# A change to a kernel

A Trainium2 kernel in Tile for eight cores. Each change is traced through the code before it is run; then its result is given, and at the end why.

## The kernel

This version passes the check below.

~~~python
import numpy as np
import concourse.bass as bass
import concourse.tile as tile
from concourse import mybir
ACT = mybir.ActivationFunctionType
ALU = mybir.AluOpType
F32 = mybir.dt.float32
BF16 = mybir.dt.bfloat16
F16 = mybir.dt.float16
_ALL8 = ("core_a", "core_b", "hbm")
S, D, I, E = 2048, 256, 176, 8
NT = S // 128
NCH = 4
EI = E * I
NB = EI // 128
GROUPS = [list(range(8))]
SCALE = 1.0 / float(np.sqrt(128.0))
EPS = 1e-5
def input_shard_spec():
    return {
        "L0_attn_wq_codes": (None, _ALL8), "L0_attn_wq_scales": (None, _ALL8), "L0_attn_bq": (_ALL8,),
        "L0_attn_wk_codes": (None, _ALL8), "L0_attn_wk_scales": (None, _ALL8), "L0_attn_bk": (_ALL8,),
        "L0_attn_wv_codes": (None, _ALL8), "L0_attn_wv_scales": (None, _ALL8), "L0_attn_bv": (_ALL8,),
        "L0_attn_wo_codes": (_ALL8, None), "L0_attn_wo_scales": (_ALL8, None),
    }
def kernel(tc: tile.TileContext, ins: dict, outs: list) -> None:
    nc = tc.nc
    out = outs[0]
    g = {k[3:]: v for k, v in ins.items()}
    x = g["attn_x"]
    pid = nc.sync.partition_id()
    from contextlib import ExitStack
    with ExitStack() as ctx:
        const = ctx.enter_context(tc.sbuf_pool(name="const", bufs=1))
        work = ctx.enter_context(tc.sbuf_pool(name="work", bufs=2))
        ppool = ctx.enter_context(tc.sbuf_pool(name="ppool", bufs=2))
        small = ctx.enter_context(tc.sbuf_pool(name="small", bufs=4))
        ps_s = ctx.enter_context(tc.psum_pool(name="ps_s", bufs=2))
        ps_o = ctx.enter_context(tc.psum_pool(name="ps_o", bufs=2))
        ps_m = ctx.enter_context(tc.psum_pool(name="ps_m", bufs=2))
        x_sb = const.tile([128, NT, D], BF16, name="x_sb")
        xv = x[0].rearrange("(p j) d -> p j d", j=NT)
        for q in range(4):
            (nc.sync if q % 2 == 0 else nc.scalar).dma_start(out=x_sb[:, 4 * q:4 * q + 4, :], in_=xv[:, 4 * q:4 * q + 4, :])
        ident_np = np.eye(128, dtype=np.float32)
        ident_f = const.tile([128, 128], F32, name="ident_f")
        nc.gpsimd.dma_start(out=ident_f[:], in_=nc.inline_tensor(ident_np, name="ident_c")[:, :])
        ident = const.tile([128, 128], F16, name="ident")
        nc.vector.tensor_copy(ident[:], ident_f[:])
        W = {}
        for n in ("wq", "wk", "wv", "wo"):
            codes = const.tile([128, 2, 256], BF16, name=f"{n}_codes_sb")
            scl = const.tile([128, 2, 256], BF16, name=f"{n}_scl_sb")
            nc.gpsimd.dma_start(out=codes[:], in_=g[f"attn_{n}_codes"].rearrange("(k p) f -> p k f", p=128))
            sc = g[f"attn_{n}_scales"]
            for b in range(4):
                nc.gpsimd.dma_start(out=scl[32 * b:32 * b + 32, :, :],
                                    in_=sc.rearrange("(k b) f -> b k f", b=4)[b:b + 1].broadcast_to([32, 2, 256]))
            w = const.tile([128, 2, 256], BF16, name=f"{n}_sb")
            nc.gpsimd.tensor_tensor(w[:], codes[:], scl[:], ALU.mult)
            W[n] = w
        bias = {}
        for n in ("bq", "bk", "bv"):
            t = const.tile([128, 2], BF16, name=f"{n}_raw")
            nc.gpsimd.dma_start(out=t[:], in_=g[f"attn_{n}"].rearrange("(h p) -> p h", p=128))
            t32 = const.tile([128, 2], F32, name=f"{n}_f")
            nc.gpsimd.tensor_copy(t32[:], t[:])
            bias[n] = t32
        bo_sb = const.tile([128, D], BF16, name="bo_sb")
        nc.gpsimd.dma_start(out=bo_sb[:], in_=g["attn_bo"].rearrange("(o d) -> o d", o=1).broadcast_to([128, D]))
        wr = const.tile([128, 2, E], BF16, name="wr")
        nc.gpsimd.dma_start(out=wr[:], in_=g["ffn_Wr"].rearrange("(k p) e -> p k e", p=128))
        wg = const.tile([128, 2, EI], BF16, name="wg")
        wu = const.tile([128, 2, EI], BF16, name="wu")
        for t, n in ((wg, "ffn_Wg"), (wu, "ffn_Wu")):
            for k in range(2):
                nc.gpsimd.dma_start(out=t[:, k, :].rearrange("p (e i) -> p e i", e=E),
                                    in_=g[n][:, 128 * k:128 * k + 128, :].rearrange("e p i -> p e i"))
        wd = const.tile([128, NB, D], BF16, name="wd")
        nc.gpsimd.dma_start(out=wd[:], in_=g["ffn_Wd"].rearrange("e i d -> (e i) d").rearrange("(b p) d -> p b d", p=128))
        x_own = const.tile([64, NCH, D], BF16, name="x_own")
        xo = x[0][bass.ds(pid * 256, 256), :].rearrange("(p c j) d -> j p c d", c=NCH, j=4)
        for jj in range(4):
            nc.sync.dma_start(out=x_own[16 * jj:16 * jj + 16, :, :], in_=xo[jj])
        sel_np = np.zeros((128, 112), np.float32)
        for p in range(128):
            sel_np[p, 48 + p % 16] = 1.0
        sel_f = const.tile([128, 112], F32, name="sel_f")
        nc.gpsimd.dma_start(out=sel_f[:], in_=nc.inline_tensor(sel_np, name="sel_c")[:, :])
        sel = const.tile([128, 112], F16, name="sel")
        nc.vector.tensor_copy(sel[:], sel_f[:])
        esel_np = np.zeros((E, EI), np.float32)
        for e in range(E):
            esel_np[e, e * I:(e + 1) * I] = 0.5
        esel_f = const.tile([E, EI], F32, name="esel_f")
        nc.gpsimd.dma_start(out=esel_f[:], in_=nc.inline_tensor(esel_np, name="esel_c")[:, :])
        esel = const.tile([E, EI], F16, name="esel")
        nc.vector.tensor_copy(esel[:], esel_f[:])
        ones = const.tile([128, 128], F16, name="ones")
        nc.vector.memset(ones[:], 1.0)
        mhalf = const.tile([128, 4], F32, name="mhalf")
        nc.vector.memset(mhalf[:], -0.5)
        def rstd_of(dst, var, n):
            nc.vector.tensor_scalar(dst, var, EPS, None, ALU.add)
            nc.gpsimd.tensor_tensor(dst, dst, mhalf[:dst.shape[0], :n], ALU.pow)
        xnT = const.tile([128, 2, S], F16, name="xnT")
        for q in range(4):
            st = small.tile([128, 4, 6], F32, name="st", tag="st")
            mv = small.tile([128, 4, 2], F32, name="mv", tag="mv")
            rs = small.tile([128, 4], F32, name="rs", tag="rs")
            for jj in range(4):
                nc.vector.bn_stats(st[:, jj, :], x_sb[:, 4 * q + jj, :])
                nc.vector.bn_aggr(mv[:, jj, :], st[:, jj, :])
            rstd_of(rs[:], mv[:, :, 1], 4)
            xn = work.tile([128, 4, D], F16, name="xn", tag="xn")
            for jj in range(4):
                nc.vector.tensor_scalar(xn[:, jj, :], x_sb[:, 4 * q + jj, :], mv[:, jj, 0:1], rs[:, jj:jj + 1], ALU.subtract, ALU.mult)
            tp = ps_m.tile([128, 2, 512], F16, name="tp", tag="m")
            for k in range(2):
                for jj in range(4):
                    nc.tensor.transpose(tp[:, k, 128 * jj:128 * jj + 128], xn[:, jj, 128 * k:128 * k + 128], ident[:])
            nc.scalar.copy(xnT[:, :, 512 * q:512 * q + 512], tp[:])
        qT = const.tile([128, 2, S], F16, name="qT")
        kT = const.tile([128, 2, S], F16, name="kT")
        v = const.tile([128, NT, 256], F16, name="v")
        def proj(dst, w, b, h, c, eng):
            ps = ps_m.tile([128, 512], F32, name="pj", tag="m")
            for k in range(2):
                nc.tensor.matmul(ps[:], lhsT=W[w][:, k, 128 * h:128 * h + 128], rhs=xnT[:, k, 512 * c:512 * c + 512], start=k == 0, stop=k == 1)
            if eng == "v":
                nc.vector.tensor_scalar(dst[:, h, 512 * c:512 * c + 512], ps[:], bias[b][:, h:h + 1], None, ALU.add)
            else:
                nc.scalar.activation(dst[:, h, 512 * c:512 * c + 512], ps[:], ACT.Identity, bias=bias[b][:, h:h + 1])
        def vproj(j2):
            ps = ps_m.tile([128, 2, 256], F32, name="pv", tag="m")
            for jj in range(2):
                for k in range(2):
                    j = 2 * j2 + jj
                    nc.tensor.matmul(ps[:, jj, :], lhsT=xnT[:, k, 128 * j:128 * j + 128], rhs=W["wv"][:, k, :], start=k == 0, stop=k == 1)
            nc.scalar.copy(v[:, 2 * j2:2 * j2 + 2, :], ps[:])
        bvr = const.tile([128, 2, 128], BF16, name="bvr")
        for h in range(2):
            nc.vector.tensor_scalar(bvr[:, h, :], ones[:], bias["bv"][:, h:h + 1], None, ALU.mult)
        bias_o = const.tile([128, D], F32, name="bias_o")
        def mk_bias_o():
            ps = ps_m.tile([128, 512], F32, name="bo", tag="m")
            for h in range(2):
                nc.tensor.matmul(ps[:, :D], lhsT=bvr[:, h, :], rhs=W["wo"][:, h, :], start=h == 0, stop=h == 1)
            nc.vector.scalar_tensor_tensor(bias_o[:], bo_sb[:], 0.125, ps[:, :D], ALU.mult, ALU.add)
        def attn(c, h):
            P = ppool.tile([128, NT, 512], F16, name="P", tag="P")
            po = ps_o.tile([128, 512], F32, name="po", tag="o")
            acc = work.tile([128, 2, 512], F16, name="acc", tag="acc")
            NG = NT // 2
            def qk(gi):
                s = ps_s.tile([128, 2, 512], F32, name="s", tag="s")
                for i in range(2):
                    kb = 2 * gi + i
                    nc.tensor.matmul(s[:, i, :], lhsT=kT[:, h, 128 * kb:128 * kb + 128], rhs=qT[:, h, 512 * c:512 * c + 512], start=True, stop=True)
                nc.scalar.activation(P[:, 2 * gi:2 * gi + 2, :], s[:], ACT.Exp, scale=SCALE)
            def pv(gi):
                for i in range(2):
                    kb = 2 * gi + i
                    nc.tensor.matmul(po[:], lhsT=v[:, kb, 128 * h:128 * h + 128], rhs=P[:, kb, :], start=kb == 0, stop=kb == NT - 1)
                if gi == 1:
                    nc.vector.tensor_tensor(acc[:], P[:, 0:2, :], P[:, 2:4, :], ALU.add)
                elif gi > 1:
                    nc.vector.tensor_tensor(acc[:], acc[:], P[:, 2 * gi:2 * gi + 2, :], ALU.add)
            qk(0)
            for gi in range(1, NG):
                qk(gi)
                pv(gi - 1)
            pv(NG - 1)
            accf = work.tile([128, 512], F16, name="accf", tag="accf")
            nc.vector.tensor_tensor(accf[:], acc[:, 0, :], acc[:, 1, :], ALU.add)
            oT = work.tile([128, 512], F16, name="oT", tag=f"oT{h}")
            nc.vector.tensor_scalar(oT[:], po[:], 1.0 / 256.0, None, ALU.mult)
            lp = ps_m.tile([128, 512], F32, name="lp", tag="m")
            for t in range(4):
                nc.tensor.matmul(lp[:, t:t + 1], lhsT=accf[:, 128 * t:128 * t + 128], rhs=ones[:, 0:1], start=True, stop=True)
            r = small.tile([128, 4], F32, name="r", tag=f"r{h}")
            l256 = small.tile([128, 4], F32, name="l256", tag=f"l{h}")
            nc.vector.tensor_scalar(l256[:], lp[:, 0:4], 1.0 / 256.0, None, ALU.mult)
            nc.vector.reciprocal(r[:], l256[:])
            return oT, r
        def outproj(c, o):
            part = work.tile([128, 4, D], F16, name="part", tag="part")
            for t in range(4):
                ps = ps_m.tile([128, 2, 256], F32, name="op", tag="m")
                for h in range(2):
                    nc.tensor.matmul(ps[:, h, :], lhsT=o[h][0][:, 128 * t:128 * t + 128], rhs=W["wo"][:, h, :], start=True, stop=True)
                tmp = work.tile([128, D], F32, name="tmp", tag="optmp")
                nc.vector.scalar_tensor_tensor(tmp[:], ps[:, 0, :], o[0][1][:, t:t + 1], bias_o[:], ALU.mult, ALU.add)
                nc.vector.scalar_tensor_tensor(part[:, t, :], ps[:, 1, :], o[1][1][:, t:t + 1], tmp[:], ALU.mult, ALU.add)
            recv = work.tile([128, 4, D], F16, name="recv", tag="recv")
            with tc.collective(replica_groups=GROUPS, shared_outs=[recv[:]], sems=1) as cc:
                (rsem,) = cc.sems
                inc = cc.remote_dma_broadcast_einops(
                    recv[:].rearrange("p j d -> p (j d)"), part[:].rearrange("p j d -> p (j d)"),
                    remote_sem=rsem, rearrange="R (S p) f -> S (R p) f")
                cc.wait_inc(rsem, inc, acquire=[recv[:]])
            return recv
        def norm_stats(src, n):
            st = small.tile([128, 6], F32, name="st2", tag="st2")
            mv = small.tile([128, 2], F32, name="mv2", tag="mv2")
            rs = small.tile([128, 1], F32, name="rs2", tag="rs2")
            nc.vector.bn_stats(st[:n, :], src)
            nc.vector.bn_aggr(mv[:n, :], st[:n, :])
            rstd_of(rs[:n, :], mv[:n, 1:2], 1)
            return mv, rs
        def post(c, recv):
            n = 64
            pa = ps_m.tile([128, 512], F32, name="pa", tag="m")
            for jj in range(4):
                nc.tensor.matmul(pa[:n, :D], lhsT=sel[:, 48 - 16 * jj:48 - 16 * jj + n], rhs=recv[:, jj, :], start=jj == 0, stop=jj == 3)
            mv, rs = norm_stats(pa[:n, :D], n)
            x1 = work.tile([64, D], F32, name="x1", tag="x1")
            nc.vector.tensor_scalar(x1[:], pa[:n, :D], mv[:n, 0:1], rs[:n, :], ALU.subtract, ALU.mult)
            nc.vector.tensor_tensor(x1[:], x1[:], x_own[:, c, :], ALU.add)
            mv, rs = norm_stats(x1[:], n)
            xn2 = work.tile([64, D], F16, name="xn2", tag="xn2")
            nc.vector.tensor_scalar(xn2[:], x1[:], mv[:n, 0:1], rs[:n, :], ALU.subtract, ALU.mult)
            tp = ps_m.tile([128, 2, n], F16, name="tp2", tag="m")
            for k in range(2):
                nc.tensor.transpose(tp[:, k, :], xn2[:, 128 * k:128 * k + 128], ident[:n, :n])
            xT = work.tile([128, 2, n], F16, name="xT", tag="xT")
            nc.vector.tensor_copy(xT[:], tp[:])
            pr = ps_m.tile([128, 512], F32, name="pr", tag="m")
            for k in range(2):
                nc.tensor.matmul(pr[:n, :E], lhsT=xT[:, k, :], rhs=wr[:, k, :], start=k == 0, stop=k == 1)
            lg = small.tile([64, E], F32, name="lg", tag="lg")
            nc.vector.tensor_copy(lg[:], pr[:n, :E])
            m8 = small.tile([64, 8], F32, name="m8", tag="m8")
            nc.vector.max(m8[:], lg[:])
            nm = small.tile([64, 1], F32, name="nm", tag="nm")
            nc.vector.tensor_scalar(nm[:], m8[:, 0:1], -1.0, None, ALU.mult)
            ex = small.tile([64, E], F32, name="ex", tag="ex")
            nc.scalar.activation(ex[:], lg[:], ACT.Exp, bias=nm[:])
            nc.vector.memset(m8[:, 2:8], 3.0e38)
            rep = small.tile([64, E], F32, name="rep", tag="rep")
            nc.vector.match_replace(rep[:], m8[:], lg[:], -3.0e38)
            comb = small.tile([64, E], F32, name="comb", tag="comb")
            sm = small.tile([64, 1], F32, name="sm", tag="sm")
            nc.vector.scalar_tensor_tensor(comb[:], rep[:], -3.0e38, ex[:], ALU.is_le, ALU.mult, accum_out=sm[:])
            rc = small.tile([64, 1], F32, name="rc", tag="rc")
            nc.vector.reciprocal(rc[:], sm[:])
            cmb = small.tile([64, E], F16, name="cmb", tag="cmb")
            nc.vector.tensor_scalar(cmb[:], comb[:], rc[:], None, ALU.mult)
            tpc = ps_m.tile([128, n], F16, name="tpc", tag="m")
            nc.tensor.transpose(tpc[:E, :], cmb[:], ident[:n, :n])
            cT = small.tile([E, n], F16, name="cT", tag="cT")
            nc.vector.tensor_copy(cT[:], tpc[:E, :])
            h = work.tile([128, NB, n], BF16, name="h", tag="h")
            for b0, b1 in ((0, 6), (6, 11)):
                nb = b1 - b0
                gu = ps_s.tile([128, 2, 512], F32, name="gu", tag="s")
                pc = ps_m.tile([128, 512], F32, name="pc", tag="m")
                for i, w in ((0, wg), (1, wu)):
                    for b in range(b0, b1):
                        for k in range(2):
                            nc.tensor.matmul(gu[:, i, (b - b0) * n:(b - b0 + 1) * n], lhsT=w[:, k, 128 * b:128 * b + 128], rhs=xT[:, k, :], start=k == 0, stop=k == 1)
                for b in range(b0, b1):
                    nc.tensor.matmul(pc[:, (b - b0) * n:(b - b0 + 1) * n], lhsT=esel[:, 128 * b:128 * b + 128], rhs=cT[:], start=True, stop=True)
                th = work.tile([128, 6 * n], BF16, name="th", tag="th")
                nc.scalar.activation(th[:, :nb * n], gu[:, 0, :nb * n], ACT.Tanh, scale=0.5)
                t1 = work.tile([128, 6 * n], F32, name="t1", tag="t1")
                nc.vector.scalar_tensor_tensor(t1[:, :nb * n], th[:, :nb * n], 1.0, gu[:, 0, :nb * n], ALU.add, ALU.mult)
                nc.vector.tensor_tensor(t1[:, :nb * n], t1[:, :nb * n], gu[:, 1, :nb * n], ALU.mult)
                nc.vector.tensor_tensor(h[:, b0:b1, :], t1[:, :nb * n].rearrange("p (b n) -> p b n", n=n), pc[:, :nb * n].rearrange("p (b n) -> p b n", n=n), ALU.mult)
            py = ps_m.tile([128, 512], F32, name="py", tag="m")
            for b in range(NB):
                nc.tensor.matmul(py[:n, :D], lhsT=h[:, b, :], rhs=wd[:, b, :], start=b == 0, stop=b == NB - 1)
            mv, rs = norm_stats(py[:n, :D], n)
            y = work.tile([64, D], F32, name="y", tag="y")
            nc.vector.tensor_scalar(y[:], py[:n, :D], mv[:n, 0:1], rs[:n, :], ALU.subtract, ALU.mult)
            ob = work.tile([64, D], BF16, name="ob", tag="ob")
            nc.vector.tensor_tensor(ob[:], y[:], x1[:], ALU.add)
            every = work.tile([64, 8, D], BF16, name="every", tag="every")
            with tc.collective(replica_groups=GROUPS, shared_outs=[every[:]], sems=1) as cc:
                (rsem,) = cc.sems
                inc = cc.remote_dma_broadcast_einops(every[:], ob[:], remote_sem=rsem, repeat="R p f -> S p R f")
                cc.wait_inc(rsem, inc, acquire=[every[:]])
            ov = out[0].rearrange("(r p c j) d -> c j p r d", r=8, c=NCH, j=4)
            for jj in range(4):
                nc.sync.dma_start(out=ov[c, jj], in_=every[16 * jj:16 * jj + 16, :, :])
        for c in range(4):
            proj(kT, "wk", "bk", 0, c, "s")
        proj(qT, "wq", "bq", 0, 0, "v")
        for j2 in range(8):
            vproj(j2)
        mk_bias_o()
        o0 = attn(0, 0)
        for c in range(4):
            proj(kT, "wk", "bk", 1, c, "v")
        proj(qT, "wq", "bq", 1, 0, "v")
        o1 = attn(0, 1)
        for c in range(1, 4):
            for h in range(2):
                proj(qT, "wq", "bq", h, c, "v")
        recv = outproj(0, (o0, o1))
        for c in range(1, 4):
            o = (attn(c, 0), attn(c, 1))
            post(c - 1, recv)
            recv = outproj(c, o)
        post(3, recv)
~~~

## The check

Each version is built for the chip and then run in the instruction-level simulator with its race detector on. The run must end, and the outputs must be finite and agree with the reference within bounds. A version can fail by a data race, a semaphore race, a deadlock, NaN or inf, wrong values, a read of memory that it has not written, or a refusal by the build. The simulator fills memory that was never written with NaN and refuses most reads of bytes that still belong to an earlier tile. Tile gives a tile its slot at its first write; tiles of one tag take their slots in the order in which the code first writes them, while other ready work may be reordered; a deadlock over slots is found when the kernel is built. The race detector takes semaphore waits and drains, with what follows from them, as order. Queue order serves between TensorE's matmuls and transposes, except in the row-tile case below; on another engine it does not order a compute instruction's write after an earlier compute instruction's read, whatever the distance. It also counts as data races, when nothing orders them, two engines on one PSUM bank and 32-partition quadrant, reads included; two matmuls from different row tiles of one tiling mode into one bank and quadrant; and two Pool instructions in which different Q7 cores both read or both write the same 16 partitions, the cores being counted from each operand's start partition. A wait on an engine's compute instruction covers its earlier compute instructions. Most reads of SBUF or PSUM bytes last written under another tensor's name are refused, padding included.

## Change 1, to the kernel above

~~~diff
--- before.py
+++ after.py
@@ -1,3 +1,4 @@
+from contextlib import ExitStack
 import numpy as np
 import concourse.bass as bass
 import concourse.tile as tile
@@ -9,8 +10,8 @@
 F16 = mybir.dt.float16
 _ALL8 = ("core_a", "core_b", "hbm")
 S, D, I, E = 2048, 256, 176, 8
+NCH = 4
 NT = S // 128
-NCH = 4
 EI = E * I
 NB = EI // 128
 GROUPS = [list(range(8))]
@@ -25,11 +26,10 @@
     }
 def kernel(tc: tile.TileContext, ins: dict, outs: list) -> None:
     nc = tc.nc
-    out = outs[0]
+    out = outs[0][0]
     g = {k[3:]: v for k, v in ins.items()}
-    x = g["attn_x"]
+    x = g["attn_x"][0]
     pid = nc.sync.partition_id()
-    from contextlib import ExitStack
     with ExitStack() as ctx:
         const = ctx.enter_context(tc.sbuf_pool(name="const", bufs=1))
         work = ctx.enter_context(tc.sbuf_pool(name="work", bufs=2))
@@ -38,99 +38,109 @@
         ps_s = ctx.enter_context(tc.psum_pool(name="ps_s", bufs=2))
         ps_o = ctx.enter_context(tc.psum_pool(name="ps_o", bufs=2))
         ps_m = ctx.enter_context(tc.psum_pool(name="ps_m", bufs=2))
+        ctx.enter_context(tc.manual_schedule())
         x_sb = const.tile([128, NT, D], BF16, name="x_sb")
-        xv = x[0].rearrange("(p j) d -> p j d", j=NT)
-        for q in range(4):
-            (nc.sync if q % 2 == 0 else nc.scalar).dma_start(out=x_sb[:, 4 * q:4 * q + 4, :], in_=xv[:, 4 * q:4 * q + 4, :])
-        ident_np = np.eye(128, dtype=np.float32)
-        ident_f = const.tile([128, 128], F32, name="ident_f")
-        nc.gpsimd.dma_start(out=ident_f[:], in_=nc.inline_tensor(ident_np, name="ident_c")[:, :])
+        xv = x.rearrange("(c p j) d -> c p j d", c=NCH, j=4)
+        for q in range(NCH):
+            (nc.sync if q % 2 == 0 else nc.scalar).dma_start(out=x_sb[:, 4 * q:4 * q + 4, :], in_=xv[q])
         ident = const.tile([128, 128], F16, name="ident")
-        nc.vector.tensor_copy(ident[:], ident_f[:])
+        nc.gpsimd.memset(ident[:], 0.0)
+        nc.gpsimd.affine_select(out=ident[:], in_=ident[:], compare_op=ALU.not_equal, fill=1.0, base=0,
+                                pattern=[[-1, 128]], channel_multiplier=1)
         W = {}
-        for n in ("wq", "wk", "wv", "wo"):
+        def load_w(n, dq):
             codes = const.tile([128, 2, 256], BF16, name=f"{n}_codes_sb")
             scl = const.tile([128, 2, 256], BF16, name=f"{n}_scl_sb")
-            nc.gpsimd.dma_start(out=codes[:], in_=g[f"attn_{n}_codes"].rearrange("(k p) f -> p k f", p=128))
-            sc = g[f"attn_{n}_scales"]
+            dq.dma_start(out=codes[:], in_=g[f"attn_{n}_codes"].rearrange("(k p) f -> p k f", p=128))
+            sc = g[f"attn_{n}_scales"].rearrange("(k b) f -> b k f", b=4)
             for b in range(4):
-                nc.gpsimd.dma_start(out=scl[32 * b:32 * b + 32, :, :],
-                                    in_=sc.rearrange("(k b) f -> b k f", b=4)[b:b + 1].broadcast_to([32, 2, 256]))
-            w = const.tile([128, 2, 256], BF16, name=f"{n}_sb")
-            nc.gpsimd.tensor_tensor(w[:], codes[:], scl[:], ALU.mult)
+                dq.dma_start(out=scl[32 * b:32 * b + 32, :, :], in_=sc[b:b + 1].broadcast_to([32, 2, 256]))
+            W[n] = (const.tile([128, 2, 256], BF16, name=f"{n}_sb"), codes, scl)
+        def dequant(n, eng):
+            w, codes, scl = W[n]
+            eng.tensor_tensor(w[:], codes[:], scl[:], ALU.mult)
             W[n] = w
         bias = {}
-        for n in ("bq", "bk", "bv"):
+        def load_b(n, dq):
             t = const.tile([128, 2], BF16, name=f"{n}_raw")
-            nc.gpsimd.dma_start(out=t[:], in_=g[f"attn_{n}"].rearrange("(h p) -> p h", p=128))
-            t32 = const.tile([128, 2], F32, name=f"{n}_f")
-            nc.gpsimd.tensor_copy(t32[:], t[:])
-            bias[n] = t32
+            dq.dma_start(out=t[:], in_=g[f"attn_{n}"].rearrange("(h p) -> p h", p=128))
+            bias[n] = (const.tile([128, 2], F32, name=f"{n}_f"), t)
+        load_w("wk", nc.sync)
+        load_w("wq", nc.scalar)
+        load_b("bk", nc.sync)
+        load_b("bq", nc.sync)
+        load_w("wv", nc.sync)
+        load_w("wo", nc.sync)
+        load_b("bv", nc.sync)
         bo_sb = const.tile([128, D], BF16, name="bo_sb")
-        nc.gpsimd.dma_start(out=bo_sb[:], in_=g["attn_bo"].rearrange("(o d) -> o d", o=1).broadcast_to([128, D]))
+        nc.sync.dma_start(out=bo_sb[:], in_=g["attn_bo"].rearrange("(o d) -> o d", o=1).broadcast_to([128, D]))
+        x_own = const.tile([64, NCH, D], BF16, name="x_own")
+        xo = x[bass.ds(pid * 64, 2048 - 64 * 7), :]
+        nc.sync.dma_start(out=x_own[:], in_=bass.AP(tensor=xo.tensor, offset=xo.offset, ap=[[D, 64], [512 * D, NCH], [1, D]]) if False else
+                          x.rearrange("(c r m) d -> r m c d", c=NCH, r=8)[bass.ds(pid, 1)][0])
         wr = const.tile([128, 2, E], BF16, name="wr")
-        nc.gpsimd.dma_start(out=wr[:], in_=g["ffn_Wr"].rearrange("(k p) e -> p k e", p=128))
+        nc.sync.dma_start(out=wr[:], in_=g["ffn_Wr"].rearrange("(k p) e -> p k e", p=128))
         wg = const.tile([128, 2, EI], BF16, name="wg")
         wu = const.tile([128, 2, EI], BF16, name="wu")
         for t, n in ((wg, "ffn_Wg"), (wu, "ffn_Wu")):
             for k in range(2):
-                nc.gpsimd.dma_start(out=t[:, k, :].rearrange("p (e i) -> p e i", e=E),
-                                    in_=g[n][:, 128 * k:128 * k + 128, :].rearrange("e p i -> p e i"))
+                nc.sync.dma_start(out=t[:, k, :].rearrange("p (e i) -> p e i", e=E),
+                                  in_=g[n][:, 128 * k:128 * k + 128, :].rearrange("e p i -> p e i"))
         wd = const.tile([128, NB, D], BF16, name="wd")
-        nc.gpsimd.dma_start(out=wd[:], in_=g["ffn_Wd"].rearrange("e i d -> (e i) d").rearrange("(b p) d -> p b d", p=128))
-        x_own = const.tile([64, NCH, D], BF16, name="x_own")
-        xo = x[0][bass.ds(pid * 256, 256), :].rearrange("(p c j) d -> j p c d", c=NCH, j=4)
-        for jj in range(4):
-            nc.sync.dma_start(out=x_own[16 * jj:16 * jj + 16, :, :], in_=xo[jj])
-        sel_np = np.zeros((128, 112), np.float32)
+        nc.sync.dma_start(out=wd[:], in_=g["ffn_Wd"].rearrange("e i d -> (e i) d").rearrange("(b p) d -> p b d", p=128))
+        sel_np = np.zeros((128, 67), np.float16)
         for p in range(128):
-            sel_np[p, 48 + p % 16] = 1.0
-        sel_f = const.tile([128, 112], F32, name="sel_f")
-        nc.gpsimd.dma_start(out=sel_f[:], in_=nc.inline_tensor(sel_np, name="sel_c")[:, :])
-        sel = const.tile([128, 112], F16, name="sel")
-        nc.vector.tensor_copy(sel[:], sel_f[:])
-        esel_np = np.zeros((E, EI), np.float32)
+            sel_np[p, 4 * (p % 16) + 3] = 1.0
+        sel = const.tile([128, 67], F16, name="sel")
+        nc.sync.dma_start(out=sel[:], in_=nc.inline_tensor(sel_np, name="sel_c")[:, :])
+        esel_np = np.zeros((E, EI), np.float16)
         for e in range(E):
             esel_np[e, e * I:(e + 1) * I] = 0.5
-        esel_f = const.tile([E, EI], F32, name="esel_f")
-        nc.gpsimd.dma_start(out=esel_f[:], in_=nc.inline_tensor(esel_np, name="esel_c")[:, :])
         esel = const.tile([E, EI], F16, name="esel")
-        nc.vector.tensor_copy(esel[:], esel_f[:])
+        nc.sync.dma_start(out=esel[:], in_=nc.inline_tensor(esel_np, name="esel_c")[:, :])
         ones = const.tile([128, 128], F16, name="ones")
-        nc.vector.memset(ones[:], 1.0)
+        nc.gpsimd.memset(ones[:], 1.0)
         mhalf = const.tile([128, 4], F32, name="mhalf")
-        nc.vector.memset(mhalf[:], -0.5)
-        def rstd_of(dst, var, n):
-            nc.vector.tensor_scalar(dst, var, EPS, None, ALU.add)
-            nc.gpsimd.tensor_tensor(dst, dst, mhalf[:dst.shape[0], :n], ALU.pow)
+        nc.gpsimd.memset(mhalf[:], -0.5)
         xnT = const.tile([128, 2, S], F16, name="xnT")
-        for q in range(4):
+        qT = const.tile([128, 2, S], F16, name="qT")
+        kT = const.tile([128, 2, S], F16, name="kT")
+        v = const.tile([128, NT, 256], F16, name="v")
+        xns = {}
+        def ln1(q):
             st = small.tile([128, 4, 6], F32, name="st", tag="st")
             mv = small.tile([128, 4, 2], F32, name="mv", tag="mv")
             rs = small.tile([128, 4], F32, name="rs", tag="rs")
             for jj in range(4):
                 nc.vector.bn_stats(st[:, jj, :], x_sb[:, 4 * q + jj, :])
+            for jj in range(4):
                 nc.vector.bn_aggr(mv[:, jj, :], st[:, jj, :])
-            rstd_of(rs[:], mv[:, :, 1], 4)
+            nc.vector.tensor_scalar(rs[:], mv[:, :, 1], EPS, None, ALU.add)
+            nc.gpsimd.tensor_tensor(rs[:], rs[:], mhalf[:], ALU.pow)
             xn = work.tile([128, 4, D], F16, name="xn", tag="xn")
-            for jj in range(4):
-                nc.vector.tensor_scalar(xn[:, jj, :], x_sb[:, 4 * q + jj, :], mv[:, jj, 0:1], rs[:, jj:jj + 1], ALU.subtract, ALU.mult)
+            xns[q] = xn
+            return lambda: [nc.vector.tensor_scalar(xn[:, jj, :], x_sb[:, 4 * q + jj, :], mv[:, jj, 0:1], rs[:, jj:jj + 1], ALU.subtract, ALU.mult)
+                            for jj in range(4)]
+        def transp(q):
+            xn = xns[q]
             tp = ps_m.tile([128, 2, 512], F16, name="tp", tag="m")
             for k in range(2):
                 for jj in range(4):
                     nc.tensor.transpose(tp[:, k, 128 * jj:128 * jj + 128], xn[:, jj, 128 * k:128 * k + 128], ident[:])
             nc.scalar.copy(xnT[:, :, 512 * q:512 * q + 512], tp[:])
-        qT = const.tile([128, 2, S], F16, name="qT")
-        kT = const.tile([128, 2, S], F16, name="kT")
-        v = const.tile([128, NT, 256], F16, name="v")
-        def proj(dst, w, b, h, c, eng):
+        def proj(dst, w, b, h, c, eng="v"):
             ps = ps_m.tile([128, 512], F32, name="pj", tag="m")
             for k in range(2):
                 nc.tensor.matmul(ps[:], lhsT=W[w][:, k, 128 * h:128 * h + 128], rhs=xnT[:, k, 512 * c:512 * c + 512], start=k == 0, stop=k == 1)
+            d = dst[:, h, 512 * c:512 * c + 512]
             if eng == "v":
-                nc.vector.tensor_scalar(dst[:, h, 512 * c:512 * c + 512], ps[:], bias[b][:, h:h + 1], None, ALU.add)
+                nc.vector.tensor_scalar(d, ps[:], bias[b][:, h:h + 1], None, ALU.add)
             else:
-                nc.scalar.activation(dst[:, h, 512 * c:512 * c + 512], ps[:], ACT.Identity, bias=bias[b][:, h:h + 1])
+                nc.scalar.activation(d, ps[:], ACT.Identity, bias=bias[b][:, h:h + 1])
+        def kproj(h, c, eng="v"):
+            proj(kT, "wk", "bk", h, c, eng)
+        def qproj(h, c, eng="v"):
+            proj(qT, "wq", "bq", h, c, eng)
         def vproj(j2):
             ps = ps_m.tile([128, 2, 256], F32, name="pv", tag="m")
             for jj in range(2):
@@ -138,93 +148,132 @@
                     j = 2 * j2 + jj
                     nc.tensor.matmul(ps[:, jj, :], lhsT=xnT[:, k, 128 * j:128 * j + 128], rhs=W["wv"][:, k, :], start=k == 0, stop=k == 1)
             nc.scalar.copy(v[:, 2 * j2:2 * j2 + 2, :], ps[:])
-        bvr = const.tile([128, 2, 128], BF16, name="bvr")
-        for h in range(2):
-            nc.vector.tensor_scalar(bvr[:, h, :], ones[:], bias["bv"][:, h:h + 1], None, ALU.mult)
         bias_o = const.tile([128, D], F32, name="bias_o")
         def mk_bias_o():
+            nc.gpsimd.tensor_copy(bias["bv"][0][:], bias["bv"][1][:])
+            bvr = const.tile([128, 2, 128], BF16, name="bvr")
+            for h in range(2):
+                nc.vector.tensor_scalar(bvr[:, h, :], ones[:], bias["bv"][0][:, h:h + 1], None, ALU.mult)
             ps = ps_m.tile([128, 512], F32, name="bo", tag="m")
             for h in range(2):
                 nc.tensor.matmul(ps[:, :D], lhsT=bvr[:, h, :], rhs=W["wo"][:, h, :], start=h == 0, stop=h == 1)
             nc.vector.scalar_tensor_tensor(bias_o[:], bo_sb[:], 0.125, ps[:, :D], ALU.mult, ALU.add)
-        def attn(c, h):
-            P = ppool.tile([128, NT, 512], F16, name="P", tag="P")
-            po = ps_o.tile([128, 512], F32, name="po", tag="o")
-            acc = work.tile([128, 2, 512], F16, name="acc", tag="acc")
-            NG = NT // 2
-            def qk(gi):
-                s = ps_s.tile([128, 2, 512], F32, name="s", tag="s")
-                for i in range(2):
-                    kb = 2 * gi + i
-                    nc.tensor.matmul(s[:, i, :], lhsT=kT[:, h, 128 * kb:128 * kb + 128], rhs=qT[:, h, 512 * c:512 * c + 512], start=True, stop=True)
-                nc.scalar.activation(P[:, 2 * gi:2 * gi + 2, :], s[:], ACT.Exp, scale=SCALE)
-            def pv(gi):
-                for i in range(2):
-                    kb = 2 * gi + i
-                    nc.tensor.matmul(po[:], lhsT=v[:, kb, 128 * h:128 * h + 128], rhs=P[:, kb, :], start=kb == 0, stop=kb == NT - 1)
-                if gi == 1:
-                    nc.vector.tensor_tensor(acc[:], P[:, 0:2, :], P[:, 2:4, :], ALU.add)
-                elif gi > 1:
-                    nc.vector.tensor_tensor(acc[:], acc[:], P[:, 2 * gi:2 * gi + 2, :], ALU.add)
-            qk(0)
-            for gi in range(1, NG):
-                qk(gi)
-                pv(gi - 1)
-            pv(NG - 1)
-            accf = work.tile([128, 512], F16, name="accf", tag="accf")
-            nc.vector.tensor_tensor(accf[:], acc[:, 0, :], acc[:, 1, :], ALU.add)
-            oT = work.tile([128, 512], F16, name="oT", tag=f"oT{h}")
-            nc.vector.tensor_scalar(oT[:], po[:], 1.0 / 256.0, None, ALU.mult)
+        seg = {}
+        def qk(step):
+            s_i, gi = divmod(step, 8)
+            c, h = divmod(s_i, 2)
+            if gi == 0:
+                seg[s_i] = dict(
+                    P=ppool.tile([128, NT, 512], F16, name="P", tag="P"),
+                    po=ps_o.tile([128, 512], F32, name="po", tag="o"),
+                    acc=work.tile([128, 2, 512], F16, name="acc", tag="acc"),
+                    accp=work.tile([128, 2, 512], F16, name="accp", tag="accp"))
+            P = seg[s_i]["P"]
+            s = ps_s.tile([128, 2, 512], F32, name="s", tag="s")
+            for i in range(2):
+                kb = 2 * gi + i
+                nc.tensor.matmul(s[:, i, :], lhsT=kT[:, h, 128 * kb:128 * kb + 128], rhs=qT[:, h, 512 * c:512 * c + 512], start=True, stop=True)
+            nc.scalar.activation(P[:, 2 * gi:2 * gi + 2, :], s[:], ACT.Exp, scale=SCALE)
+        def pv(step):
+            s_i, gi = divmod(step, 8)
+            c, h = divmod(s_i, 2)
+            sg = seg[s_i]
+            P, po = sg["P"], sg["po"]
+            for i in range(2):
+                kb = 2 * gi + i
+                nc.tensor.matmul(po[:], lhsT=v[:, kb, 128 * h:128 * h + 128], rhs=P[:, kb, :], start=kb == 0, stop=kb == NT - 1)
+            pg = lambda a: P[:, 2 * a:2 * a + 2, :]
+            acc, accp = sg["acc"], sg["accp"]
+            if gi == 2:
+                nc.gpsimd.tensor_tensor(accp[:], pg(1), pg(2), ALU.add)
+            elif gi == 4:
+                nc.gpsimd.tensor_tensor(accp[:], accp[:], pg(4), ALU.add)
+            elif gi == 3:
+                nc.vector.tensor_tensor(acc[:], pg(0), pg(3), ALU.add)
+            elif gi in (5, 6, 7):
+                nc.vector.tensor_tensor(acc[:], acc[:], pg(gi), ALU.add)
+                if gi == 6:
+                    nc.vector.tensor_tensor(acc[:], acc[:], accp[:], ALU.add)
+        def finish_o(s_i, split=False):
+            sg = seg[s_i]
+            oT = sg["oT"] = work.tile([128, 512], F16, name="oT", tag=f"oT{s_i % 2}")
+            if split:
+                nc.scalar.mul(oT[:, :256], sg["po"][:, :256], 1.0 / 256.0)
+                nc.vector.tensor_scalar(oT[:, 256:], sg["po"][:, 256:], 1.0 / 256.0, None, ALU.mult)
+            else:
+                nc.scalar.mul(oT[:], sg["po"][:], 1.0 / 256.0)
+        def finish_l(s_i):
+            sg = seg[s_i]
+            acc = sg["acc"]
             lp = ps_m.tile([128, 512], F32, name="lp", tag="m")
             for t in range(4):
-                nc.tensor.matmul(lp[:, t:t + 1], lhsT=accf[:, 128 * t:128 * t + 128], rhs=ones[:, 0:1], start=True, stop=True)
-            r = small.tile([128, 4], F32, name="r", tag=f"r{h}")
-            l256 = small.tile([128, 4], F32, name="l256", tag=f"l{h}")
+                for i in range(2):
+                    nc.tensor.matmul(lp[:, t:t + 1], lhsT=acc[:, i, 128 * t:128 * t + 128], rhs=ones[:, 0:1], start=i == 0, stop=i == 1)
+            l256 = small.tile([128, 4], F32, name="l256", tag="l256")
+            r = sg["r"] = small.tile([128, 4], F32, name="r", tag="r")
             nc.vector.tensor_scalar(l256[:], lp[:, 0:4], 1.0 / 256.0, None, ALU.mult)
             nc.vector.reciprocal(r[:], l256[:])
-            return oT, r
-        def outproj(c, o):
-            part = work.tile([128, 4, D], F16, name="part", tag="part")
-            for t in range(4):
-                ps = ps_m.tile([128, 2, 256], F32, name="op", tag="m")
-                for h in range(2):
-                    nc.tensor.matmul(ps[:, h, :], lhsT=o[h][0][:, 128 * t:128 * t + 128], rhs=W["wo"][:, h, :], start=True, stop=True)
-                tmp = work.tile([128, D], F32, name="tmp", tag="optmp")
-                nc.vector.scalar_tensor_tensor(tmp[:], ps[:, 0, :], o[0][1][:, t:t + 1], bias_o[:], ALU.mult, ALU.add)
-                nc.vector.scalar_tensor_tensor(part[:, t, :], ps[:, 1, :], o[1][1][:, t:t + 1], tmp[:], ALU.mult, ALU.add)
-            recv = work.tile([128, 4, D], F16, name="recv", tag="recv")
+        ch = [dict() for _ in range(NCH)]
+        def outproj(c, h, t2):
+            sg = seg[2 * c + h]
+            if h == 0 and t2 == 0:
+                ch[c]["t0"] = work.tile([128, 4, D], F32, name="t0", tag="t0")
+                ch[c]["part"] = work.tile([128, 4, D], F16, name="part", tag="part")
+            ps = ps_m.tile([128, 2, 256], F32, name="op", tag="m")
+            for i in range(2):
+                t = 2 * t2 + i
+                nc.tensor.matmul(ps[:, i, :], lhsT=sg["oT"][:, 128 * t:128 * t + 128], rhs=W["wo"][:, h, :], start=True, stop=True)
+            for i in range(2):
+                t = 2 * t2 + i
+                add = bias_o[:] if h == 0 else ch[c]["t0"][:, t, :]
+                dst = ch[c]["t0"] if h == 0 else ch[c]["part"]
+                nc.vector.scalar_tensor_tensor(dst[:, t, :], ps[:, i, :], sg["r"][:, t:t + 1], add, ALU.mult, ALU.add)
+        def a2a(c):
+            part = ch[c]["part"]
+            recv = ch[c]["recv"] = work.tile([128, 4, D], F16, name="recv", tag="recv")
             with tc.collective(replica_groups=GROUPS, shared_outs=[recv[:]], sems=1) as cc:
                 (rsem,) = cc.sems
                 inc = cc.remote_dma_broadcast_einops(
                     recv[:].rearrange("p j d -> p (j d)"), part[:].rearrange("p j d -> p (j d)"),
                     remote_sem=rsem, rearrange="R (S p) f -> S (R p) f")
                 cc.wait_inc(rsem, inc, acquire=[recv[:]])
-            return recv
-        def norm_stats(src, n):
-            st = small.tile([128, 6], F32, name="st2", tag="st2")
-            mv = small.tile([128, 2], F32, name="mv2", tag="mv2")
-            rs = small.tile([128, 1], F32, name="rs2", tag="rs2")
-            nc.vector.bn_stats(st[:n, :], src)
-            nc.vector.bn_aggr(mv[:n, :], st[:n, :])
-            rstd_of(rs[:n, :], mv[:n, 1:2], 1)
-            return mv, rs
-        def post(c, recv):
+        def post(c, tail=False):
             n = 64
+            recv = ch[c]["recv"]
             pa = ps_m.tile([128, 512], F32, name="pa", tag="m")
             for jj in range(4):
-                nc.tensor.matmul(pa[:n, :D], lhsT=sel[:, 48 - 16 * jj:48 - 16 * jj + n], rhs=recv[:, jj, :], start=jj == 0, stop=jj == 3)
-            mv, rs = norm_stats(pa[:n, :D], n)
+                nc.tensor.matmul(pa[:n, :D], lhsT=sel[:, 3 - jj:3 - jj + n], rhs=recv[:, jj, :], start=jj == 0, stop=jj == 3)
+            def stats(src):
+                st = small.tile([64, 6], F32, name="st2", tag="st2")
+                mv = small.tile([64, 2], F32, name="mv2", tag="mv2")
+                rs = small.tile([64, 1], F32, name="rs2", tag="rs2")
+                nc.vector.bn_stats(st[:], src)
+                nc.vector.bn_aggr(mv[:], st[:])
+                nc.vector.tensor_scalar(rs[:], mv[:, 1:2], EPS, None, ALU.add)
+                nc.gpsimd.tensor_tensor(rs[:], rs[:], mhalf[:n, :1], ALU.pow)
+                return mv, rs
+            if not tail:
+                pas = work.tile([64, D], F32, name="pas", tag="pas")
+                nc.scalar.copy(pas[:], pa[:n, :D])
+                pa = pas
+            mv, rs = stats(pa[:n, :D])
+            yield
+            yield
             x1 = work.tile([64, D], F32, name="x1", tag="x1")
-            nc.vector.tensor_scalar(x1[:], pa[:n, :D], mv[:n, 0:1], rs[:n, :], ALU.subtract, ALU.mult)
+            nc.vector.tensor_scalar(x1[:], pa[:n, :D], mv[:, 0:1], rs[:], ALU.subtract, ALU.mult)
             nc.vector.tensor_tensor(x1[:], x1[:], x_own[:, c, :], ALU.add)
-            mv, rs = norm_stats(x1[:], n)
+            mv, rs = stats(x1[:])
+            yield
+            yield
             xn2 = work.tile([64, D], F16, name="xn2", tag="xn2")
-            nc.vector.tensor_scalar(xn2[:], x1[:], mv[:n, 0:1], rs[:n, :], ALU.subtract, ALU.mult)
+            nc.vector.tensor_scalar(xn2[:], x1[:], mv[:, 0:1], rs[:], ALU.subtract, ALU.mult)
+            yield
             tp = ps_m.tile([128, 2, n], F16, name="tp2", tag="m")
             for k in range(2):
                 nc.tensor.transpose(tp[:, k, :], xn2[:, 128 * k:128 * k + 128], ident[:n, :n])
             xT = work.tile([128, 2, n], F16, name="xT", tag="xT")
             nc.vector.tensor_copy(xT[:], tp[:])
+            yield
             pr = ps_m.tile([128, 512], F32, name="pr", tag="m")
             for k in range(2):
                 nc.tensor.matmul(pr[:n, :E], lhsT=xT[:, k, :], rhs=wr[:, k, :], start=k == 0, stop=k == 1)
@@ -239,67 +288,161 @@
             nc.vector.memset(m8[:, 2:8], 3.0e38)
             rep = small.tile([64, E], F32, name="rep", tag="rep")
             nc.vector.match_replace(rep[:], m8[:], lg[:], -3.0e38)
-            comb = small.tile([64, E], F32, name="comb", tag="comb")
-            sm = small.tile([64, 1], F32, name="sm", tag="sm")
-            nc.vector.scalar_tensor_tensor(comb[:], rep[:], -3.0e38, ex[:], ALU.is_le, ALU.mult, accum_out=sm[:])
-            rc = small.tile([64, 1], F32, name="rc", tag="rc")
-            nc.vector.reciprocal(rc[:], sm[:])
-            cmb = small.tile([64, E], F16, name="cmb", tag="cmb")
-            nc.vector.tensor_scalar(cmb[:], comb[:], rc[:], None, ALU.mult)
-            tpc = ps_m.tile([128, n], F16, name="tpc", tag="m")
-            nc.tensor.transpose(tpc[:E, :], cmb[:], ident[:n, :n])
+            yield
+            rounds = ((0, 6), (6, 11)) if tail else ((0, 4), (4, 8), (8, 11))
+            h = work.tile([128, NB, n], BF16, name="h", tag="h")
             cT = small.tile([E, n], F16, name="cT", tag="cT")
-            nc.vector.tensor_copy(cT[:], tpc[:E, :])
-            h = work.tile([128, NB, n], BF16, name="h", tag="h")
-            for b0, b1 in ((0, 6), (6, 11)):
+            def combine():
+                comb = small.tile([64, E], F32, name="comb", tag="comb")
+                sm = small.tile([64, 1], F32, name="sm", tag="sm")
+                nc.vector.scalar_tensor_tensor(comb[:], rep[:], -3.0e38, ex[:], ALU.is_le, ALU.mult, accum_out=sm[:])
+                rc = small.tile([64, 1], F32, name="rc", tag="rc")
+                nc.vector.reciprocal(rc[:], sm[:])
+                cmb = small.tile([64, E], F16, name="cmb", tag="cmb")
+                nc.vector.tensor_scalar(cmb[:], comb[:], rc[:], None, ALU.mult)
+                return cmb
+            def comb_t(cmb):
+                tpc = ps_m.tile([128, n], F16, name="tpc", tag="m")
+                nc.tensor.transpose(tpc[:E, :], cmb[:], ident[:n, :n])
+                nc.vector.tensor_copy(cT[:], tpc[:E, :])
+            def gate_up(b0, b1):
                 nb = b1 - b0
-                gu = ps_s.tile([128, 2, 512], F32, name="gu", tag="s")
-                pc = ps_m.tile([128, 512], F32, name="pc", tag="m")
+                if tail:
+                    gu = ps_s.tile([128, 2, 512], F32, name="gu", tag="s")
+                else:
+                    gu = ps_m.tile([128, 2, 256], F32, name="gu", tag="m")
                 for i, w in ((0, wg), (1, wu)):
                     for b in range(b0, b1):
                         for k in range(2):
                             nc.tensor.matmul(gu[:, i, (b - b0) * n:(b - b0 + 1) * n], lhsT=w[:, k, 128 * b:128 * b + 128], rhs=xT[:, k, :], start=k == 0, stop=k == 1)
+                th = work.tile([128, nb * n], BF16, name="th", tag=f"th{nb}")
+                nc.scalar.activation(th[:], gu[:, 0, :nb * n], ACT.Tanh, scale=0.5)
+                return gu, th
+            def act_mul(b0, b1, gu, th):
+                nb = b1 - b0
+                t1 = work.tile([128, nb * n], F32, name="t1", tag=f"t1{nb}")
+                nc.vector.scalar_tensor_tensor(t1[:], th[:], 1.0, gu[:, 0, :nb * n], ALU.add, ALU.mult)
+                nc.vector.tensor_tensor(t1[:], t1[:], gu[:, 1, :nb * n], ALU.mult)
+                return t1
+            def scale(b0, b1, t1):
+                nb = b1 - b0
+                pc = ps_m.tile([128, 512], F32, name="pc", tag="m")
                 for b in range(b0, b1):
                     nc.tensor.matmul(pc[:, (b - b0) * n:(b - b0 + 1) * n], lhsT=esel[:, 128 * b:128 * b + 128], rhs=cT[:], start=True, stop=True)
-                th = work.tile([128, 6 * n], BF16, name="th", tag="th")
-                nc.scalar.activation(th[:, :nb * n], gu[:, 0, :nb * n], ACT.Tanh, scale=0.5)
-                t1 = work.tile([128, 6 * n], F32, name="t1", tag="t1")
-                nc.vector.scalar_tensor_tensor(t1[:, :nb * n], th[:, :nb * n], 1.0, gu[:, 0, :nb * n], ALU.add, ALU.mult)
-                nc.vector.tensor_tensor(t1[:, :nb * n], t1[:, :nb * n], gu[:, 1, :nb * n], ALU.mult)
-                nc.vector.tensor_tensor(h[:, b0:b1, :], t1[:, :nb * n].rearrange("p (b n) -> p b n", n=n), pc[:, :nb * n].rearrange("p (b n) -> p b n", n=n), ALU.mult)
+                nc.vector.tensor_tensor(h[:, b0:b1, :], t1[:].rearrange("p (b n) -> p b n", n=n), pc[:, :nb * n].rearrange("p (b n) -> p b n", n=n), ALU.mult)
+            if tail:
+                gts = [gate_up(b0, b1) for b0, b1 in rounds]
+                cmb = combine()
+                comb_t(cmb)
+                t1s = [act_mul(*b, *gt) for b, gt in zip(rounds, gts)]
+                for b, t1 in zip(rounds, t1s):
+                    scale(*b, t1)
+            else:
+                cmb = combine()
+                yield
+                comb_t(cmb)
+                yield
+                for b in rounds:
+                    gt = gate_up(*b)
+                    yield
+                    t1 = act_mul(*b, *gt)
+                    scale(*b, t1)
+                    yield
             py = ps_m.tile([128, 512], F32, name="py", tag="m")
             for b in range(NB):
                 nc.tensor.matmul(py[:n, :D], lhsT=h[:, b, :], rhs=wd[:, b, :], start=b == 0, stop=b == NB - 1)
-            mv, rs = norm_stats(py[:n, :D], n)
+            if not tail:
+                pys = work.tile([64, D], F32, name="pys", tag="pys")
+                nc.scalar.copy(pys[:], py[:n, :D])
+                py = pys
+            mv, rs = stats(py[:n, :D])
+            yield
+            yield
             y = work.tile([64, D], F32, name="y", tag="y")
-            nc.vector.tensor_scalar(y[:], py[:n, :D], mv[:n, 0:1], rs[:n, :], ALU.subtract, ALU.mult)
+            nc.vector.tensor_scalar(y[:], py[:n, :D], mv[:, 0:1], rs[:], ALU.subtract, ALU.mult)
             ob = work.tile([64, D], BF16, name="ob", tag="ob")
             nc.vector.tensor_tensor(ob[:], y[:], x1[:], ALU.add)
+            yield
             every = work.tile([64, 8, D], BF16, name="every", tag="every")
             with tc.collective(replica_groups=GROUPS, shared_outs=[every[:]], sems=1) as cc:
                 (rsem,) = cc.sems
                 inc = cc.remote_dma_broadcast_einops(every[:], ob[:], remote_sem=rsem, repeat="R p f -> S p R f")
                 cc.wait_inc(rsem, inc, acquire=[every[:]])
-            ov = out[0].rearrange("(r p c j) d -> c j p r d", r=8, c=NCH, j=4)
-            for jj in range(4):
-                nc.sync.dma_start(out=ov[c, jj], in_=every[16 * jj:16 * jj + 16, :, :])
-        for c in range(4):
-            proj(kT, "wk", "bk", 0, c, "s")
-        proj(qT, "wq", "bq", 0, 0, "v")
-        for j2 in range(8):
-            vproj(j2)
-        mk_bias_o()
-        o0 = attn(0, 0)
-        for c in range(4):
-            proj(kT, "wk", "bk", 1, c, "v")
-        proj(qT, "wq", "bq", 1, 0, "v")
-        o1 = attn(0, 1)
-        for c in range(1, 4):
+            yield
+            yield
+            nc.sync.dma_start(out=out.rearrange("(c r m) d -> c m r d", c=NCH, r=8)[c], in_=every[:])
+        ap0 = ln1(0)
+        for n in ("bk", "bq"):
+            nc.gpsimd.tensor_copy(bias[n][0][:], bias[n][1][:])
+        bias["bk"], bias["bq"] = bias["bk"][0], bias["bq"][0]
+        ap0()
+        transp(0)
+        dequant("wk", nc.vector)
+        dequant("wq", nc.vector)
+        kproj(0, 0)
+        qproj(0, 0)
+        dequant("wv", nc.gpsimd)
+        ap1 = ln1(1)
+        ap1()
+        transp(1)
+        vproj(0)
+        vproj(1)
+        dequant("wo", nc.gpsimd)
+        ap2 = ln1(2)
+        ap2()
+        tasks = []
+        def at(step, *fns):
+            tasks.append([step, iter(fns)])
+        def chain(step, gen):
+            tasks.append([step, gen])
+        at(0, lambda: transp(2), lambda: vproj(2))
+        at(0, lambda: kproj(0, 1), lambda: vproj(3))
+        at(1, lambda: ln1(3)())
+        at(2, lambda: transp(3), lambda: vproj(4))
+        at(2, lambda: kproj(0, 2), lambda: vproj(5))
+        at(4, lambda: kproj(0, 3), lambda: vproj(6), lambda: qproj(1, 0))
+        at(4, lambda: None, lambda: vproj(7), lambda: kproj(1, 0))
+        at(8, lambda: kproj(1, 1), mk_bias_o, lambda: kproj(1, 2), lambda: None, lambda: kproj(1, 3))
+        for c in range(1, NCH):
             for h in range(2):
-                proj(qT, "wq", "bq", h, c, "v")
-        recv = outproj(0, (o0, o1))
-        for c in range(1, 4):
-            o = (attn(c, 0), attn(c, 1))
-            post(c - 1, recv)
-            recv = outproj(c, o)
-        post(3, recv)
+                at(16 * c + 8 * h - 3, lambda c=c, h=h: qproj(h, c))
+        for c in range(NCH):
+            s0 = 16 * c + 8
+            at(s0, lambda c=c: finish_o(2 * c), lambda c=c: finish_l(2 * c), lambda: None,
+               lambda c=c: outproj(c, 0, 0), lambda c=c: outproj(c, 0, 1))
+            if c < NCH - 1:
+                s1 = s0 + 8
+                at(s1, lambda c=c: finish_o(2 * c + 1), lambda c=c: finish_l(2 * c + 1), lambda: None,
+                   lambda c=c: outproj(c, 1, 0), lambda c=c: outproj(c, 1, 1), lambda c=c: a2a(c))
+        def run_tasks(step, chains_only=False):
+            for t in tasks:
+                if chains_only and not hasattr(t[1], "send"):
+                    continue
+                if t[0] <= step and t[1] is not None:
+                    f = next(t[1], StopIteration)
+                    if f is StopIteration:
+                        t[1] = None
+                    elif callable(f):
+                        f()
+        def post_when_ready(c):
+            yield from post(c)
+        for c in range(NCH - 1):
+            chain(16 * c + 23, post_when_ready(c))
+        qk(0)
+        for step in range(64):
+            if step < 63:
+                qk(step + 1)
+            run_tasks(step)
+            pv(step)
+            run_tasks(step, True)
+        step = 64
+        finish_o(7, split=True)
+        finish_l(7)
+        outproj(3, 1, 0)
+        outproj(3, 1, 1)
+        a2a(3)
+        while any(t[1] is not None for t in tasks):
+            run_tasks(step)
+            step += 1
+        for _ in post(3, tail=True):
+            pass
~~~

### Trace

1. Hunks in order.
   - Imports and order of constants change. `out = outs[0][0]` and `x = g["attn_x"][0]` drop the batch dim.
   - `manual_schedule()` is entered.
   - `x_sb` is laid out "(c p j)". The identity is built on GpSimd. Weight and bias loads move to sync/scalar queues, with dequantising apart.
   - `x_own` is one DMA, `sel` is [128,67], and `sel`/`esel` load directly as float16.
   - `ln1` and `transp` become functions.
   - `attn` is split into `qk`, `pv`, `finish_o`, `finish_l`. `outproj` goes by head and half, and `a2a` is separate.
   - `post` is a generator with its non-tail `gu` in tag "m".
   - The driver is a 64-step loop with a task list.

2. Do the token layouts agree? `x_sb[p, 4q+j]` holds token 512q+4p+j, so xnT column 512q+128j+p is that token. `part[p,t]` of chunk c is token 512c+4p+t. "R (S p) f -> S (R p) f" sends p=16S+u to core S, giving token 512c+64S+4u+t. `sel[p, 4*(p%16)+3]=1` sliced at 3-jj puts row p into output 4u+jj; the slice ends at 67 at most. `x_own` from "(c r m) d -> r m c d" at r=pid is token 512c+64r+m, m=4u+jj. The output view "c m r d" matches `every[p, R, f]`. All agree. The unused `xo` has length 1600, and 448+1600=2048 stays in bounds; the `if False` arm is never evaluated.

3. Identity and constants: `affine_select` evaluates p-i, keeps 0 where it is nonzero and fills 1 on the diagonal. All are SBUF writes by GpSimd, which is legal. `mhalf` and `ones` are written before first use.

4. Are W and bias entries used as the right type? `load_w` stores a tuple and `dequant` replaces it by `w`. wk, wq, wv and wo are all dequantised before the loop, each before its first matmul. `bias["bk"], bias["bq"]` are replaced by their F32 tiles before `kproj(0,0)`. `bias["bv"]` remains a tuple, and `mk_bias_o` indexes `[0]` and `[1]` accordingly.

5. Are the moved loads legal on the new queues? The Trainium skill's DMA page makes casts GpSimd-only. `sel` and `esel` are float16 on both sides. x was already loaded bf16 by sync. For the codes, scales, biases and FFN weights the DRAM dtype is not printed; a BF16 bias tile converted afterwards to F32 suggests bf16 storage. This remains a residual risk.

6. Is kT written before each read? `qk(g)` needs chunk g//2. Step 1 calls `qk(2)`; `kproj(0,1)` ran in step 0 with `transp(1)` done. Step 3 calls `qk(4)`; `kproj(0,2)` ran in step 2 after `transp(2)` in step 0. Step 5 calls `qk(6)`; `kproj(0,3)` ran in step 4, with `ln1(3)` in 1 and `transp(3)` in 2. For head 1, `qproj(1,0)` and `kproj(1,0)` run in step 6 and `qk(8)` comes in step 7. `kproj(1,1)`, (1,2), (1,3) run in 8, 10, 12, ahead of the uses in 9, 11, 13. Later q projections at 16c+8h-3 precede the use at 16c+8h-1.

7. v: `pv(j)` needs `vproj(j)`. 0 and 1 run beforehand; 2 and 3 in step 1; 4 and 5 in step 3; 6 and 7 in step 5. Tasks run before `pv(step)`, so every one is in time, and each xnT chunk exists.

8. Is the softmax sum whole? accp takes groups 1, 2, 4; acc takes 0, 3, 5, 6, accp, 7. All eight appear once. `finish_l` comes after `pv` of group 7 and sums both halves in PSUM with start/stop, replacing `accf`.

9. Output projection: `finish_o` at 16c+8, `finish_l` next, `outproj(c,0,*)` at 16c+11 and 16c+12. `mk_bias_o` is step 9, before step 11. Head 1 ends at 16c+20, `a2a` at 16c+21, and `post(c)` first advances at 16c+23. For c=3, head 0 is finished at step 60 and head 1 after the loop, then `a2a(3)`.

10. Does a PSUM slot cycle arise? Banks: ps_s 4, ps_o 2, ps_m 2, eight in all. In the chains `pa` and `py` are copied out before a yield, so only `gu` crosses one. The chain advances twice per step; its tenth advance, the first `gate_up`, is the second pass of step 16c+27, and `act_mul` follows in the first pass of 16c+28. Between them sits one "m" tile, `outproj(c+1,0,1)`. Around the second round there is one `qproj` at 16c+29. The order gu, op, pc makes pc wait at worst for `act_mul`, which is already ahead of it and needs no later matmul. No cycle. For c=2 fewer tasks exist.

11. Do chains overlap? A post takes about 21 advances, under 11 steps, and the next starts 16 later. Chain 2, from 55, has 18 advances through step 63 and finishes in the while loop. List iterators have no `send`, so `chains_only` skips them; exhausted entries become None.

12. Other slots: P(s+2) is first written at step 8s+15, after `pv(8s+7)`. po of s+2 follows `finish_o(s)`. xn(2) follows `transp(0)`, and xn(3) follows `transp(1)`. In the tail both `gu` tiles take ps_s, whose s tiles are finished.

13. `finish_o(7, split=True)` has ScalarE and VectorE reading one po bank, columns 0-255 and 256-511. The PSUM page counts even two reads as a collision. Both name the same tile, however, and Tile serialises same-bank pairs of two engines within a tensor, so the reads get a wait. The non-tail `gu` bank has its groups opened one after another, so clearing bits loses no data.

14. SBUF: constants about 75 KiB, P 32, work roughly 50, well below 208 KiB.

15. Weighing: no fault was found. The riskiest new access is the split read of po, closed by Tile's bank tracking across engines. Uncertainty remains over unprinted DRAM dtypes and over `manual_schedule` with the collectives. The forecast is a pass.

Verdict before the run: it passes the check (chance of passing: 80 in 100).

### Result

The version passed the check.

## Why change 1 passed

A near version deadlocked:

~~~text
concourse.bass_interp.DeadlockException: Deadlock detected!
Tile lp_1022 (needed by I-1023, InstMatmult from kernel.py::211) is waiting for a slot of tag 'm' of pool 'ps_m' (bufs=2); all of that tag's slots are held by pa_1004, py_976.
If the tiles on a line above must be live at the same time, raise bufs= for their tag or give some of them another tag.
Core 0, ins I-1024, InstMatmult from kernel.py::211 deadlocked waiting for instruction I-1023, InstMatmult from kernel.py::211 to start in instruction I-1024
Core 0, ins I-1025, InstMatmult from kernel.py::211 deadlocked waiting for instruction I-1024, InstMatmult from kernel.py::211 to start in instruction I-1025
[cut]
~~~

From that version to this one:

~~~diff
--- before.py
+++ after.py
@@ -253,4 +253,8 @@
                 nc.gpsimd.tensor_tensor(rs[:], rs[:], mhalf[:n, :1], ALU.pow)
                 return mv, rs
+            if not tail:
+                pas = work.tile([64, D], F32, name="pas", tag="pas")
+                nc.scalar.copy(pas[:], pa[:n, :D])
+                pa = pas
             mv, rs = stats(pa[:n, :D])
             yield
@@ -348,4 +352,8 @@
             for b in range(NB):
                 nc.tensor.matmul(py[:n, :D], lhsT=h[:, b, :], rhs=wd[:, b, :], start=b == 0, stop=b == NB - 1)
+            if not tail:
+                pys = work.tile([64, D], F32, name="pys", tag="pys")
+                nc.scalar.copy(pys[:], py[:n, :D])
+                py = pys
             mv, rs = stats(py[:n, :D])
             yield
@@ -407,6 +415,8 @@
                 at(s1, lambda c=c: finish_o(2 * c + 1), lambda c=c: finish_l(2 * c + 1), lambda: None,
                    lambda c=c: outproj(c, 1, 0), lambda c=c: outproj(c, 1, 1), lambda c=c: a2a(c))
-        def run_tasks(step):
+        def run_tasks(step, chains_only=False):
             for t in tasks:
+                if chains_only and not hasattr(t[1], "send"):
+                    continue
                 if t[0] <= step and t[1] is not None:
                     f = next(t[1], StopIteration)
@@ -418,5 +428,5 @@
             yield from post(c)
         for c in range(NCH - 1):
-            chain(16 * c + 24, post_when_ready(c))
+            chain(16 * c + 23, post_when_ready(c))
         qk(0)
         for step in range(64):
@@ -425,4 +435,5 @@
             run_tasks(step)
             pv(step)
+            run_tasks(step, True)
         step = 64
         finish_o(7, split=True)
~~~

Rule, from the message and the code: tag "m" of `ps_m` has `bufs=2`, and `manual_schedule()` presumably keeps the written order. Two "m" tiles whose last reads lie behind a third tile's work therefore block for ever.

`post` is the danger, since it yields between writing `pa` or `py` and using the statistics. It has 21 advances: `pa` is made in the 1st and read by `x1` in the 3rd, `py` in the 16th and read by `y` in the 18th.

The near version made one advance per step, with chains starting at 16c+24, so 21 steps overlapped the spacing of 16. Post 0 made `py` at step 39 and post 1 made `pa` at step 40. At step 41 `finish_l(4)`, listed ahead of the chains, asks for `lp`. The reads that free `py` (step 41) and `pa` (step 42) are written after it. The message names exactly those holders; the step numbers are a likely match.

Here `nc.scalar.copy(pas[:], pa[:n, :D])` and `nc.scalar.copy(pys[:], py[:n, :D])` end each PSUM life before a yield. `run_tasks(step, True)` also doubles the pace, so posts 0 and 1 span 16c+23 to 16c+33, post 2 runs from 55 to 66 because the closing loop makes one advance per step, and no two overlap. No run of either remedy alone is shown. In the interleaved posts only `gu` still crosses a yield, with one foreign "m" tile at most; in the tail post `pa` and `py` cross yields too, but nothing runs in between.

On a chip. No chip run of this version is shown, and a pass in the simulator leaves that open.

The trace in hindsight. The forecast was right. Step 10 decided it, with "`pa` and `py` are copied out before a yield, so only `gu` crosses one", and step 11 added that 21 advances fit within 16 steps.

Step 14 is false in "work roughly 50": with `bufs=2` the work pool is about 67 KiB (34,176 bytes twice), so the total is near 175 KiB, still below 208. Step 11's "List iterators" are tuple iterators, from `iter(fns)`; they lack `send` all the same.

Step 15 called the split read of `po` the riskiest access, whereas the near version broke on tag "m". Step 5 rested on a guess about DRAM dtypes; the pass settles that the loads were accepted, and settles `manual_schedule` with the collectives for the simulator.

To carry over. When a kernel under manual scheduling is cut into pieces interleaved by a task list, list each PSUM tile that lives across a yield and count the tiles of its tag written before its last read. Include overlap between successive generators, as advances over pace against their spacing.
